# A change to a kernel

A Trainium2 kernel in raw Bass. Each change is traced through the code before it is run; then its result is given, and at the end why.

## The inputs

From the reference program:

~~~python
kernel_name = 'mk_pixart_resid_d1_seqx_r8_116e7c'
~~~

The reference program's inputs, by name, type and shape:

~~~text
x: float32 [8, 128, 256]
ctx_2048: float32 [8, 128, 256]
itok_B_779_1933: int32 [8]
L0_ffn_Wg: float32 [256, 8]
L0_ffn_W1: float32 [8, 256, 352]
L0_ffn_W3: float32 [8, 256, 352]
L0_ffn_W2: float32 [8, 352, 256]
L0_ffn_sw1: float32 [256, 352]
L0_ffn_sw3: float32 [256, 352]
L0_ffn_sw2: float32 [352, 256]
~~~

## The kernel

This version passes the check below. Parts that the changes do not touch are left out, as marked.

~~~python
from contextlib import ExitStack
import concourse.bass as bass
import numpy as np
from concourse import mybir
F32 = mybir.dt.float32
F32R = mybir.dt.float32r
BF16 = mybir.dt.bfloat16
I32 = mybir.dt.int32
U32 = mybir.dt.uint32
ALU = mybir.AluOpType
ACT = mybir.ActivationFunctionType
AX_X = mybir.AxisListType.X
P = 128
B, D = 8, 256
H, HD = 8, 16
NH = B * H
NG = NH // 4
E, C, F = 8, 128, 352
DC = D // P
FC = 3
FL = F - 2 * P
SCALE = 1.0 / (64 ** 0.5 * float(np.log(20)))
EPS = 1e-5
PART = P * D
QUERY_PARTS = (0, 0, 0, 1, 1, 1, 2)
KEY_PARTS = (0, 1, 2, 0, 1, 2, 0)
SLOTS = len(QUERY_PARTS)
KA = SLOTS * HD
KT = KA + 3
TWO_ONES = float(np.array([0x3F803F80], np.uint32).view(np.float32)[0])
NV = 4
NSTACK = 4
LAG = 16
CHUNKS = ((0, 1), (1, 2), (2, 4), (4, 6), (6, B))
LATE = {3: 6, 4: 22}
IDENT, TRI, SELV, SELS, ECOL, NUMBER = 0, P, 2 * P, 4 * P, 6 * P, 6 * P + B * E
CONST_COLS = 6 * P + B * E + B
WG = E
S1, S3, S2 = 0, DC * (F + WG), DC * (F + WG) + DC * F
SCOLS = S2 + FC * D
W1, W3, W2 = 0, DC * F, 2 * DC * F
WCOLS = W2 + FC * D
UP_HALVES = ((W1, W3), (W3, W2))
NW = 5
DW = D + 2
NO_TOKEN = 4 * B * P
LOADS = ((0, 1), (1, 2), (2, 4), (4, E))
END = NH - 1 + LAG
def steps(offset, *last):
    return [LAG + H * b + H - 1 + offset for b in range(B - len(last))] + [END + n for n in last]
WEIGH = (3, 2)
OUT_HI, OUT_COPY, OUT_LO = steps(3, 4), steps(4, 5), steps(6, 5)
PLACE_SUMS, PLACE = steps(9, 0, 5), steps(12, 1, 5)
INV, NORM = steps(13, 2, 6), steps(14, 3, 7)
STATS, TRSTD, TNORM = steps(18, 5, 6, 8), steps(19, 6, 7, 9), steps(20, 7, 8, 10)
TTURN, THI, TLOW = steps(22, 8, 9, 11), steps(23, 8, 10, 12), steps(24, 8, 10, 13)
EARLY_UPS = {END + 3: 0, END + 4: 1, END + 6: 2, END + 8: 3, END + 12: 4}
EARLY_SILU, EARLY_HIDDEN = (END + 5, END + 11), (END + 6, END + 12)
EARLY_CHOICE, EARLY_LOGITS, EARLY_EXP, EARLY_COUNT = END + 8, END + 9, END + 10, END + 11
AFTER = 14
SHARED_SPLIT = 26
SHARED_PIECES = [(n * SCOLS // 6, (n + 1) * SCOLS // 6) for n in range(6)]
VTURN = [H * b + 1 for b in range(B)]
MROW = [H * b + H + 3 for b in range(B)]
X_USERS = sorted((s, kind, b) for kind, of in (("values", VTURN), ("maxima", MROW), ("tokens", TTURN))
                 for b, s in enumerate(of))
ROUTE = ("lmax", "ldif", "cand", "first", "oh", "cum", "pos", "past", "slot", "idx", "lsum", "gate")
ROUTED = ((0, 4), (4, B))
def routed(part, step):
    return part * len(ROUTE) + ROUTE.index(step) + 1
def constants():
    c = np.zeros((P, CONST_COLS), np.float32)
    r = np.arange(P)
    token = HD * (r % H) + r // H
    c[r, IDENT + r] = 1.0
    c[:, TRI:TRI + P] = token[:, None] <= token[None, :]
    for g in range(2):
        for j in range(4):
            head = 4 * g + j
            for d in range(HD):
                c[32 * j + d, SELV + g * P + H * d + head] = 1.0
                c[32 * j + HD, SELS + g * P + H * d + head] = 1.0
    c[:, ECOL:NUMBER] = np.tile(E - np.arange(E), B)[None, :]
    c[:, NUMBER:] = P * np.arange(B)[None, :] + token[:, None]
    return c
def block_kernel(nc, x, ctx_in, lens, wg, w1, w3, w2, sw1, sw3, sw2, consts, out):
    with ExitStack() as es:
        def sb(name, shape, dt):
            return es.enter_context(nc.sbuf_tensor(name, shape, dt))
        def sem(name):
            return es.enter_context(nc.semaphore(name))
        q_dram = nc.dram_tensor("q_parts", [B, 3, HD, H, D], BF16, kind="Internal").ap()
        k_dram = nc.dram_tensor("k_parts", [B, 3, HD, H, D], BF16, kind="Internal").ap()
        xd_dram = nc.dram_tensor("expert_rows", [E * C, DW], F32, kind="Internal").ap()
        out_rows = out.rearrange("b p d -> (b p) d")
        cst = sb("cst", [P, CONST_COLS], F32)
        identb = sb("identb", [P, P], BF16)
        trib = sb("trib", [P, P], BF16)
        onesb = sb("onesb", [P, P], BF16)
        selr = sb("selr", [P, 4 * P], F32R)
        xs = sb("xs", [P, B, D], F32)
        cs = sb("cs", [P, B, D], F32)
        qf = sb("qf", [P, B, D], F32)
# ... lines 104 to 120 left out
        nmr = sb("nmr", [P, 2, H * 2], F32)
        nm3 = sb("nm3", [P, 2, 3, H * 2], BF16)
        mrow = sb("mrow", [3 * H * 2, 2, P], BF16)
        ohi = sb("ohi", [P, 2, 2 * D], F32R)
        ofull = sb("ofull", [P, 2 * D], F32)
        olo = sb("olo", [P, 2, 2 * D], F32R)
        lsums = sb("lsums", [P, D], F32)
        rinv = sb("rinv", [P, D], F32)
        units = sb("units", [P, D], F32)
        att0 = sb("att0", [P, D], F32)
        over = sb("over", [P, D], F32)
        st2 = sb("st2", [P, B, 6], F32)
        mv2 = sb("mv2", [P, B, 2], F32)
        lnv2 = sb("lnv2", [P, B], F32)
# ... lines 135 to 172 left out
        idx_s = sb("idx_s", [P, B], U32)
        bank = [es.enter_context(nc.psum_tensor(f"bank{i}", [P, 512], F32)) for i in range(8)]
        mx_bank, sc_bank, O, R, X = bank[0:3], bank[3:5], bank[5], bank[6], bank[7]
        u1_bank, u3_bank, ht_bank, y_bank = bank[0:2], bank[2:4], bank[4:6], bank[6:8]
        ld_cst, ld_len = sem("ld_cst"), sem("ld_len")
        ld_ctx = [sem(f"ld_ctx{i}") for i in range(len(CHUNKS))]
        ld_x = [sem(f"ld_x{i}") for i in range(len(CHUNKS))]
# ... lines 180 to 192 left out
        cst_copied, len_f, len_ln = sem("cst_copied"), sem("len_f"), sem("len_ln")
# ... lines 194 to 197 left out
        v_turned, v_copied = sem("v_turned"), sem("v_copied")
        scored, maxed, nm_hi, nm_rest, nm_mid, nm_lo = (
            sem(s) for s in ("scored", "maxed", "nm_hi", "nm_rest", "nm_mid", "nm_lo"))
        nm_turned, nm_row = sem("nm_turned"), sem("nm_row")
        shifted, exped, valued = sem("shifted"), sem("exped"), sem("valued")
        o_hi, o_copied, o_lo, placed, sum_ln, inverted, unit, rough, product, normed, added = (
            sem(s) for s in ("o_hi", "o_copied", "o_lo", "placed", "sum_ln", "inverted", "unit", "rough", "product",
                             "normed", "added"))
        x_stats, x_mv, x_ln, x_rstd, x2_made = (sem(s) for s in ("x_stats", "x_mv", "x_ln", "x_rstd", "x2_made"))
        x_turned, x_hi, x_lo = sem("x_turned"), sem("x_hi"), sem("x_lo")
        s_hi, s_lo = sem("s_hi"), sem("s_lo")
# ... lines 209 to 217 left out
        def ring_pass(n, size):
            return n // size + 1
# ... lines 220 to 222 left out
            def channel_major(t, b):
                return bass.AP(tensor=t.tensor, offset=t.offset + b * PART, ap=[[D, HD], [HD * D, H], [1, D]])
            def load_inputs(i):
                for b in range(*CHUNKS[i]):
                    sp.dma_start(cs[:, b, :], channel_major(ctx_in, b)).then_inc(ld_ctx[i], 16)
                    sp.dma_start(xs[:, b, :], channel_major(x, b)).then_inc(ld_x[i], 16)
            def store(parts, dram, done, ready, i):
                a, z = CHUNKS[i]
                sp.wait_ge(ready, i + 1)
                sp.dma_start(
                    bass.AP(tensor=dram.tensor, offset=a * 3 * PART, ap=[[D, P], [PART, 3 * (z - a)], [1, D]]),
                    parts[:, a:z, :, :].rearrange("p b t d -> p (b t) d")).then_inc(done[i], 16)
# ... lines 235 to 254 left out
            def load_maxima(b):
                sp.wait_ge(nm_row, b + 1)
                for t in range(3):
                    sp.dma_start(qst[KA + t:KA + t + 1, b % NSTACK].rearrange("p h (u c) -> p (h u) c", u=2),
                                 mrow[16 * t:16 * t + 16, b % 2, :]).then_inc(ld_m[b % 2], 16)
# ... lines 260 to 332 left out
        def _(pool):
            def ones_rows(first, last):
                n = kst[96:P, first:last].rearrange("p n h d -> p (n h d)").bitcast(F32)
                nc.gpsimd.memset(n, TWO_ONES).then_inc(sones_set, 1)
# ... lines 337 to 340 left out
            def rest_of_keys(i):
                a, z = CHUNKS[i]
                pool.wait_ge(k_hi, i + 1)
                nc.gpsimd.tensor_tensor(rk[:, a:z, 0:D], cs[:, a:z, :], kp[:, a:z, 0, :],
                                        ALU.subtract).then_inc(k_rest, 1)
            def low_keys(i):
                a, z = CHUNKS[i]
                pool.wait_ge(k_mid, i + 1)
                nc.gpsimd.tensor_tensor(kp[:, a:z, 2, :], rk[:, a:z, 0:D], kp[:, a:z, 1, :],
                                        ALU.subtract).then_inc(k_lo, 1)
            for i in range(3):
# ... lines 352 to 357 left out
                if i == 1:
# ... lines 359 to 362 left out
                    pool.wait_ge(pad_set, 1)
            nc.gpsimd.memset(zero[:], 0.0).then_inc(empty_set, 1)
            pool.wait_ge(empty_set, 1)
            nc.gpsimd.memset(zero[:, D:D + 1].bitcast(U32), NO_TOKEN).then_inc(empty_set, 1)
            def split_maxima(b):
                n = b % 2
                pool.wait_ge(maxed, H * (b + 1))
                if b >= 2:
                    pool.wait_ge(nm_turned, b - 1)
                nc.gpsimd.tensor_copy(nm3[:, n, 0, :], nm[:, n, :]).then_inc(nm_hi, 1)
                pool.wait_ge(nm_hi, b + 1)
                nc.gpsimd.tensor_tensor(nmr[:, n, :], nm[:, n, :], nm3[:, n, 0, :], ALU.subtract).then_inc(nm_rest, 1)
                pool.wait_ge(nm_rest, b + 1)
                nc.gpsimd.tensor_copy(nm3[:, n, 1, :], nmr[:, n, :]).then_inc(nm_mid, 1)
                pool.wait_ge(nm_mid, b + 1)
                nc.gpsimd.tensor_tensor(nm3[:, n, 2, :], nmr[:, n, :], nm3[:, n, 1, :], ALU.subtract).then_inc(nm_lo, 1)
            def add_attention(b):
                pool.wait_ge(unit, b + 1)
                pool.wait_ge(rough, b + 1)
                nc.gpsimd.tensor_tensor(over[:], units[:], att0[:], ALU.mult).then_inc(product, 1)
                nc.gpsimd.tensor_tensor(xs[:, b, :], xs[:, b, :], att0[:], ALU.add).then_inc(normed, 1)
                pool.wait_ge(product, b + 1)
                pool.wait_ge(normed, b + 1)
                nc.gpsimd.tensor_tensor(xs[:, b, :], xs[:, b, :], over[:], ALU.subtract).then_inc(added, 1)
            def low_output(b):
                pool.wait_ge(o_hi, b + 1)
                pool.wait_ge(o_copied, b + 1)
                nc.gpsimd.tensor_tensor(olo[:, b % 2, :], ofull[:], ohi[:, b % 2, :].bitcast(F32),
                                        ALU.subtract).then_inc(o_lo, 1)
            def split_shared(i):
                a, z = SHARED_PIECES[i]
                pool.wait_ge(ld_shared, 16 * 5)
                nc.gpsimd.tensor_copy(shi[:, a:z], sraw[:, a:z]).then_inc(s_hi, 1)
                pool.wait_ge(s_hi, i + 1)
                nc.gpsimd.tensor_tensor(slo[:, a:z], sraw[:, a:z], shi[:, a:z].bitcast(F32),
                                        ALU.subtract).then_inc(s_lo, 1)
            for s in range(NH + LAG + AFTER):
                for when, work in ((OUT_LO[:B - 1], low_output), (NORM[:B - 2], add_attention)):
                    if s in when:
                        work(when.index(s))
                for i, first_step in LATE.items():
                    if s == first_step + 1:
                        rest_of_keys(i)
# ... lines 406 to 423 left out
            def number(e):
                return bass.IndirectOffsetOnAxis(ap=xe[:, e, D:D + 1].bitcast(U32), axis=0)
# ... lines 426 to 443 left out
        def _(dve):
            def query_stats(i):
                a, z = CHUNKS[i]
                dve.wait_ge(ld_x[i], 16 * (z - a))
                for b in range(a, z):
                    nc.vector.bn_stats(st[:, b, :], xs[:, b, :]).then_inc(q_stats, 1)
                for b in range(a, z):
                    dve.wait_ge(q_stats, b + 1)
                    nc.vector.bn_aggr(mv[:, b, :], st[:, b, :]).then_inc(q_mv, 1)
            def queries(i):
                a, z = CHUNKS[i]
                dve.wait_ge(q_rstd, i + 1)
                dve.wait_ge(len_ln, 1)
                nc.vector.scalar_tensor_tensor(rs[:, a:z], rstd[:, a:z], SCALE, lnlen[:, a:z],
                                               ALU.mult, ALU.mult).then_inc(q_rs, 1)
                dve.wait_ge(q_rs, i + 1)
                for b in range(a, z):
                    nc.vector.tensor_scalar(qf[:, b, :], xs[:, b, :], mv[:, b, 0:1], rs[:, b:b + 1],
                                            ALU.subtract, ALU.mult).then_inc(q_made, 1)
            def rest_of_queries(i):
                a, z = CHUNKS[i]
                dve.wait_ge(q_hi, i + 1)
                nc.vector.tensor_tensor(qf[:, a:z, :], qf[:, a:z, :], qp[:, a:z, 0, :],
                                        ALU.subtract).then_inc(q_rest, 1)
            def low_queries(i):
                a, z = CHUNKS[i]
                dve.wait_ge(q_mid, i + 1)
                nc.vector.tensor_tensor(qp[:, a:z, 2, :], qf[:, a:z, :], qp[:, a:z, 1, :],
                                        ALU.subtract).then_inc(q_lo, 1)
            query_stats(0)
            dve.wait_ge(ld_len, 16)
            nc.vector.tensor_copy(lenf[:], leni[:]).then_inc(len_f, 1)
            for i in range(3):
# ... lines 477 to 481 left out
                if i == 0:
                    dve.wait_ge(ld_cst, 16)
                    nc.vector.tensor_copy(identb[:], cst[:, IDENT:IDENT + P]).then_inc(cst_copied, 1)
                    nc.vector.tensor_copy(trib[:], cst[:, TRI:TRI + P]).then_inc(cst_copied, 1)
                    nc.vector.tensor_copy(selr[:], cst[:, SELV:SELV + 4 * P]).then_inc(cst_copied, 1)
            def maximum(n):
                b, h = divmod(n, H)
                dve.wait_ge(scored, n + 1)
                if h == 0 and b >= 2:
                    dve.wait_ge(nm_lo, b - 1)
                nc.vector.tensor_reduce(nm[:, b % 2, 2 * h:2 * h + 2],
                                        mx_bank[n % 3][:].rearrange("p (u c) -> p u c", u=2),
                                        AX_X, ALU.max, negate=True).then_inc(maxed, 1)
            def normalise(b):
                dve.wait_ge(inverted, b + 1)
                if b >= 1:
                    dve.wait_ge(product, b)
                    dve.wait_ge(normed, b)
                nc.vector.scalar_tensor_tensor(units[:], R[:, D:], 0.5, rinv[:], ALU.mult, ALU.mult).then_inc(unit, 1)
                nc.vector.scalar_tensor_tensor(att0[:], R[:, 0:D], 2.0, rinv[:], ALU.mult, ALU.mult).then_inc(rough, 1)
            def add_attention(b):
                dve.wait_ge(unit, b + 1)
                dve.wait_ge(rough, b + 1)
                dve.wait_ge(added, b)
                nc.vector.tensor_tensor(over[:], units[:], att0[:], ALU.mult).then_inc(product, 1)
                nc.vector.tensor_tensor(xs[:, b, :], xs[:, b, :], att0[:], ALU.add).then_inc(normed, 1)
                dve.wait_ge(product, b + 1)
                dve.wait_ge(normed, b + 1)
                nc.vector.tensor_tensor(xs[:, b, :], xs[:, b, :], over[:], ALU.subtract).then_inc(added, 1)
            def low_output(b):
                dve.wait_ge(o_hi, b + 1)
                dve.wait_ge(o_copied, b + 1)
                nc.vector.tensor_tensor(olo[:, b % 2, :], ofull[:], ohi[:, b % 2, :].bitcast(F32),
                                        ALU.subtract).then_inc(o_lo, 1)
            def token_stats(b):
                dve.wait_ge(added, b + 1)
                nc.vector.bn_stats(st2[:, b, :], xs[:, b, :]).then_inc(x_stats, 1)
                dve.wait_ge(x_stats, b + 1)
                nc.vector.bn_aggr(mv2[:, b, :], st2[:, b, :]).then_inc(x_mv, 1)
            def token_norm(b):
                dve.wait_ge(x_rstd, b + 1)
                nc.vector.tensor_scalar(x2[:, b, 0:D], xs[:, b, :], mv2[:, b, 0:1], rstd2[:, b:b + 1],
                                        ALU.subtract, ALU.mult).then_inc(x2_made, 1)
            def low_tokens(b):
                dve.wait_ge(x_hi, b + 1)
                nc.vector.tensor_tensor(xlo[:, b].rearrange("p c t -> p (c t)"), X[:, 0:D],
                                        xhi[:, b].rearrange("p c t -> p (c t)").bitcast(F32),
                                        ALU.subtract).then_inc(x_lo, 1)
            def choose(part):
                a, z = ROUTED[part]
# ... lines 532 to 561 left out
            def weigh_tokens(part):
                a, z = ROUTED[part]
                dve.wait_ge(route_exp, part + 1)
                nc.vector.tensor_reduce(lsum[:, a:z], lexp[:, a:z, :], AX_X, ALU.add).then_inc(route, 1)
                dve.wait_ge(route, routed(part, "lsum"))
                nc.vector.reciprocal(gate[:, a:z], lsum[:, a:z]).then_inc(route, 1)
                dve.wait_ge(route, routed(part, "gate"))
                nc.vector.tensor_copy(x2[:, a:z, D + 1:DW], gate[:, a:z].unsqueeze(2)).then_inc(numbered, 1)
            def shared_hidden(b):
                dve.wait_ge(silu_done, b + 1)
                nc.vector.tensor_tensor(hs[:, b, 0:F], u3_bank[b % 2][:, 0:F], sig[:, b % 2, :],
                                        ALU.mult).then_inc(h_made, 1)
            for s in range(NH + LAG + AFTER):
                if s < NH:
# ... lines 576 to 582 left out
                        rest_of_queries(i)
                    if s == first_step + 6:
                        low_queries(i)
                if s == OUT_LO[B - 1]:
                    low_output(B - 1)
                for when, work in ((NORM, normalise), (STATS, token_stats), (TNORM, token_norm), (TLOW, low_tokens)):
                    if s in when:
                        work(when.index(s))
                if s in NORM[B - 2:]:
                    add_attention(NORM.index(s))
                if s in EARLY_HIDDEN:
                    i = 2 * EARLY_HIDDEN.index(s)
                    dve.wait_ge(shifted, NH)
# ... lines 596 to 599 left out
            nc.vector.memset(hs[:, :, F:], 0.0).then_inc(hpad_set, 1)
            nc.vector.tensor_copy(x2[:, :, D:D + 1].bitcast(U32), cst[:, NUMBER:].unsqueeze(2)).then_inc(numbered, 1)
            find_rows(0)
            weigh_tokens(0)
            for b in range(4, B):
                shared_hidden(b)
            def shared_low(b):
                dve.wait_ge(h_hi, b + 1)
                nc.vector.tensor_tensor(hTlo[:, b % 2], ht_bank[b % 2][:, 0:FC * P], hThi[:, b % 2].bitcast(F32),
                                        ALU.subtract).then_inc(h_lo, 1)
            def shared_add(b):
                dve.wait_ge(down_done, b + 1)
                nc.vector.tensor_tensor(xs[:, b, :], y_bank[b % 2][:, 0:D], xs[:, b, :],
                                        ALU.add).then_inc(shared_added, 1)
            def expert_low(e, k):
                a, z = UP_HALVES[k]
                dve.wait_ge(ew_hi, 2 * (e - 1) + k + 1)
                if e >= 3:
                    dve.wait_ge(e_up, e - 1)
                nc.vector.tensor_tensor(elo[e % 2][:, a:z], wts[e % NW][:, a:z], ehi[e % 2][:, a:z].bitcast(F32),
                                        ALU.subtract).then_inc(ew_lo, 1)
            def rows_low(e):
                dve.wait_ge(xe_hi, e + 1)
                if e >= 3:
                    dve.wait_ge(e_up, e - 1)
                nc.vector.tensor_tensor(hTlo[:, e % 2, 0:D], y_bank[e % 2][:, 0:D], hThi[:, e % 2, 0:D].bitcast(F32),
                                        ALU.subtract).then_inc(xe_lo, 1)
            def expert_hidden(e):
                dve.wait_ge(e_silu, e + 1)
                if e >= 2:
                    dve.wait_ge(eh_turned, e - 1)
                nc.vector.tensor_tensor(he[:, e % 2, 0:F], u3_bank[e % 2][:, 0:F], sig[:, e % 2, :],
                                        ALU.mult).then_inc(e_h, 1)
            def expert_hT(e):
                dve.wait_ge(eh_turned, e + 1)
                if e >= 2:
                    dve.wait_ge(e_down, e - 1)
                nc.vector.tensor_copy(hTe[:, e % 2, :], ht_bank[e % 2][:, 0:FC * P]).then_inc(eh_copied, 1)
            def expert_out(e):
                dve.wait_ge(gathered[e], 16)
                dve.wait_ge(e_down, e + 1)
                nc.vector.scalar_tensor_tensor(res[:, e, :], y_bank[(e + 1) % 2][:, 0:D], xe[:, e, D + 1:DW],
                                               res[:, e, :], ALU.mult, ALU.add).then_inc(e_out, 1)
# ... lines 643 to 671 left out
        def _(act):
            nc.scalar.preload_act_table_set("natural_log_exp_and_others")
            act.wait_ge(eps_set, 1)
            def split_keys(i):
                a, z = CHUNKS[i]
                act.wait_ge(ld_ctx[i], 16 * (z - a))
                nc.scalar.copy(kp[:, a:z, 0, :], cs[:, a:z, :]).then_inc(k_hi, 1)
            def mid_keys(i):
                a, z = CHUNKS[i]
                act.wait_ge(k_rest, i + 1)
                nc.scalar.copy(kp[:, a:z, 1, :], rk[:, a:z, 0:D]).then_inc(k_mid, 1)
            def query_rstd(i):
                a, z = CHUNKS[i]
                act.wait_ge(q_mv, z)
                nc.scalar.activation(lnv[:, a:z], mv[:, a:z, 1], ACT.Ln, bias=epst[:, 0:1]).then_inc(q_ln, 1)
                act.wait_ge(q_ln, i + 1)
                nc.scalar.activation(rstd[:, a:z], lnv[:, a:z], ACT.Exp, scale=-0.5).then_inc(q_rstd, 1)
            def high_queries(i):
                a, z = CHUNKS[i]
                act.wait_ge(q_made, z)
                nc.scalar.copy(qp[:, a:z, 0, :], qf[:, a:z, :]).then_inc(q_hi, 1)
            def mid_queries(i):
                a, z = CHUNKS[i]
                act.wait_ge(q_rest, i + 1)
                nc.scalar.copy(qp[:, a:z, 1, :], qf[:, a:z, :]).then_inc(q_mid, 1)
            def values(b):
                act.wait_ge(v_turned, b + 1)
                if b == 0:
                    act.wait_ge(ones_set, 1)
                if b >= NV:
                    act.wait_ge(valued, 2 * (b - NV) + 2)
                nc.scalar.copy(vext[:, b % NV, :, :, 0:HD],
                               X[:, 0:2 * P].rearrange("p (c d h) -> p c h d", c=2, h=H)).then_inc(v_copied, 1)
# ... lines 705 to 714 left out
            def maxima_rows(b):
                act.wait_ge(nm_turned, b + 1)
                if b >= 2:
                    act.wait_ge(ld_m[b % 2], 48 * (b // 2))
                nc.scalar.copy(mrow[:, b % 2, :], X[0:48, 0:P // 2].bitcast(BF16)).then_inc(nm_row, 1)
            def exponentials(n):
                g = n // 4
                act.wait_ge(shifted, n + 1)
                if g >= 2:
                    act.wait_ge(valued, g - 1)
                nc.scalar.activation(pt[:, g % 2, n % 4, :], sc_bank[n % 2][:], ACT.Exp).then_inc(exped, 1)
            def high_output(b):
                act.wait_ge(valued, 2 * b + 2)
                if b >= 2:
                    act.wait_ge(placed, b - 1)
                nc.scalar.copy(ohi[:, b % 2, :], O[:]).then_inc(o_hi, 1)
            def copy_output(b):
                if b >= 1:
                    act.wait_ge(o_lo, b)
                nc.scalar.copy(ofull[:], O[:]).then_inc(o_copied, 1)
            def invert_sums(b):
                act.wait_ge(placed, b + 1)
                nc.scalar.activation(lsums[:], R[:, D:], ACT.Ln).then_inc(sum_ln, 1)
                act.wait_ge(sum_ln, b + 1)
                if b >= 1:
                    act.wait_ge(unit, b)
                    act.wait_ge(rough, b)
                nc.scalar.activation(rinv[:], lsums[:], ACT.Exp, scale=-1.0).then_inc(inverted, 1)
            def token_rstd(b):
                act.wait_ge(x_mv, b + 1)
                nc.scalar.activation(lnv2[:, b:b + 1], mv2[:, b, 1:2], ACT.Ln, bias=epst[:, 0:1]).then_inc(x_ln, 1)
                act.wait_ge(x_ln, b + 1)
                nc.scalar.activation(rstd2[:, b:b + 1], lnv2[:, b:b + 1], ACT.Exp, scale=-0.5).then_inc(x_rstd, 1)
            def high_tokens(b):
                act.wait_ge(x_turned, b + 1)
                nc.scalar.copy(xhi[:, b].rearrange("p c t -> p (c t)"), X[:, 0:D]).then_inc(x_hi, 1)
            def expose(part):
                a, z = ROUTED[part]
                act.wait_ge(route, routed(part, "ldif"))
                nc.scalar.activation(lexp[:, a:z, :], ldif[:, a:z, :], ACT.Exp).then_inc(route_exp, 1)
            def shared_silu(b):
                act.wait_ge(up_done, b + 1)
                if b >= 2:
                    act.wait_ge(h_made, b - 1)
                nc.scalar.activation(sig[:, b % 2, :], u1_bank[b % 2][:, 0:F], ACT.Silu).then_inc(silu_done, 1)
            def shared_logits(b):
                act.wait_ge(up_done, b + 1)
                nc.scalar.copy(lg[:, b, :], u1_bank[b % 2][:, F:F + E]).then_inc(lg_copied, 1)
            for s in range(NH + LAG + AFTER):
# ... lines 764 to 777 left out
                        high_queries(i)
                    if s == first_step + 5:
                        mid_queries(i)
                for when, work in ((OUT_HI, high_output), (OUT_COPY, copy_output), (INV, invert_sums),
                                     (TRSTD, token_rstd), (THI, high_tokens)):
                    if s in when:
                        work(when.index(s))
                if s == EARLY_SILU[1]:
# ... lines 786 to 801 left out
            def expert_high(e, k):
                a, z = UP_HALVES[k]
                act.wait_ge(ld_w[e % NW], 16 * 4 * ring_pass(e, NW))
                if e < 3:
                    act.wait_ge(up_done, B)
                else:
                    act.wait_ge(e_up, e - 1)
                nc.scalar.copy(ehi[e % 2][:, a:z], wts[e % NW][:, a:z]).then_inc(ew_hi, 1)
            def shared_high(b):
                act.wait_ge(h_turned, b + 1)
                if b >= 2:
                    act.wait_ge(down_done, b - 1)
                nc.scalar.copy(hThi[:, b % 2], ht_bank[b % 2][:, 0:FC * P]).then_inc(h_hi, 1)
# ... lines 815 to 821 left out
            def expert_rows(e):
                act.wait_ge(xe_turned, e + 1)
                if e == 0:
                    nc.scalar.copy(xdT, y_bank[0][:, 0:D]).then_inc(xe_hi, 1)
                    return
                if e < 3:
                    act.wait_ge(down_done, B)
                else:
                    act.wait_ge(e_up, e - 1)
                nc.scalar.copy(hThi[:, e % 2, 0:D], y_bank[e % 2][:, 0:D]).then_inc(xe_hi, 1)
            def expert_silu(e):
                act.wait_ge(e_up, e + 1)
                if e >= 2:
                    act.wait_ge(e_h, e - 1)
                nc.scalar.activation(sig[:, e % 2, :], u1_bank[e % 2][:, 0:F], ACT.Silu).then_inc(e_silu, 1)
# ... lines 837 to 847 left out
        def _(pe):
            ident = cst[:, IDENT:IDENT + P]
            pe.wait_ge(ld_cst, 16)
            def x_free(kind, b):
                n = next(i for i, u in enumerate(X_USERS) if u[1:] == (kind, b))
                if n:
                    _, last, k = X_USERS[n - 1]
                    pe.wait_ge({"values": v_copied, "maxima": nm_row, "tokens": x_lo}[last], k + 1)
            def turn_values(b):
                a, z = CHUNKS[chunk_of[b]]
                pe.wait_ge(ld_ctx[chunk_of[b]], 16 * (z - a))
                x_free("values", b)
                for c in range(2):
                    mm = nc.tensor.transpose(X[:, c * P:(c + 1) * P], cs[:, b, c * P:(c + 1) * P], ident)
                mm.then_inc(v_turned, 1)
            pe.wait_ge(cst_copied, 3)
            pe.wait_ge(sones_set, 2)
            def scores(n):
                b, h = divmod(n, H)
                s = b % NSTACK
                if h == 0:
                    pe.wait_ge(ld_st[s], 16 * 10 * ring_pass(b, NSTACK))
                if n >= 3:
                    pe.wait_ge(maxed, n - 2)
                for u in range(2):
                    mm = nc.tensor.matmul(mx_bank[n % 3][:, u * D:(u + 1) * D], qst[0:KA, s, h, u * P:(u + 1) * P],
                                          kst[0:KA, s, h, :], start=True, stop=True)
                mm.then_inc(scored, 1)
            def turn_maxima(b):
                pe.wait_ge(nm_lo, b + 1)
                x_free("maxima", b)
                nc.tensor.transpose(X[0:48, 0:P // 2].bitcast(BF16),
                                    nm3[:, b % 2].rearrange("p t u -> p (t u)"), identb[:]).then_inc(nm_turned, 1)
            def shifted_scores(n):
                b, h = divmod(n, H)
                s = b % NSTACK
                if h == 0:
                    pe.wait_ge(ld_m[b % 2], 48 * ring_pass(b, 2))
                if n >= 2:
                    pe.wait_ge(exped, n - 1)
                for c in range(2):
                    mm = nc.tensor.matmul(sc_bank[n % 2][:, c * D:(c + 1) * D], kst[0:KT, s, h, c * P:(c + 1) * P],
                                          qst[0:KT, s, h, :], start=True, stop=True)
                mm.then_inc(shifted, 1)
            def weigh_values(g, c):
                b, u = divmod(g, 2)
                pe.wait_ge(exped, 4 * g + 4)
                if u == 0 and b >= 1:
                    pe.wait_ge(o_copied, b)
                    pe.wait_ge(o_hi, b)
                for j in range(4):
                    mm = nc.tensor.matmul(O[32 * j:32 * j + 32, u * D:(u + 1) * D],
                                          vext[:, b % NV, c, 4 * u + j, :], pt[:, g % 2, j, c * D:(c + 1) * D],
                                          start=(c == 0), stop=(c == 1), skip_group_check=True)
                if c == 1:
                    mm.then_inc(valued, 1)
            def place(b, w):
                pe.wait_ge(o_lo, b + 1)
                if w == 1 and b >= 1:
                    pe.wait_ge(rough, b)
                for g in range(2):
                    for k, part in enumerate((ohi, olo)):
                        mm = nc.tensor.matmul(R[:, w * D:(w + 1) * D],
                                              selr[:, (2 * w + g) * P:(2 * w + g + 1) * P],
                                              part[:, b % 2, g * D:(g + 1) * D],
                                              start=(g == 0 and k == 0), stop=(g == 1 and k == 1))
                if w == 0:
                    mm.then_inc(placed, 1)
            def turn_tokens(b):
                pe.wait_ge(x2_made, b + 1)
                x_free("tokens", b)
                for c in range(DC):
                    mm = nc.tensor.transpose(X[:, c * P:(c + 1) * P], x2[:, b, c * P:(c + 1) * P], ident)
                mm.then_inc(x_turned, 1)
            def weights(t, base, width, c, n):
                return t[:, base + c * width:base + c * width + n]
            def shared_up(b):
# ... lines 925 to 933 left out
                for c in range(DC):
                    for xpart, parts in ((xhi, (shi, slo)), (xlo, (shi,))):
                        for part in parts:
# ... lines 937 to 939 left out
                            mm = nc.tensor.matmul(u3, xpart[:, b, c, :], weights(part, S3, F, c, F), start=a, stop=z)
                mm.then_inc(up_done, 1)
            def count_tokens(part):
                a, z = ROUTED[part]
                pe.wait_ge(route, routed(part, "oh"))
                if part == 0:
                    pe.wait_ge(ones_set, 2)
                    pe.wait_ge(rough, B)
                    pe.wait_ge(unit, B)
                counts = y_bank[part]
                nc.tensor.matmul(counts[:, E * a:E * z], trib[:], oh[:, a:z, :].rearrange("p b e -> p (b e)"),
                                 start=True, stop=False, skip_group_check=True)
                for b in range(z - 1):
                    n = max(a, b + 1)
                    mm = nc.tensor.matmul(counts[:, E * n:E * z].rearrange("p (b e) -> p b e", e=E),
                                          onesb[:], oh[:, b:b + 1, :].broadcast_to([P, z - n, E]),
                                          start=False, stop=(b == z - 2), skip_group_check=True)
                mm.then_inc(pos_done, 1)
            for s in range(NH + LAG + AFTER):
                if s < NH:
# ... lines 960 to 967 left out
                    b, half = divmod(s - LAG - 4 * u - 3 - WEIGH[u], H)
                    if half < 2 and 0 <= b < B:
                        weigh_values(2 * b + u, half)
                if s in PLACE_SUMS:
                    place(PLACE_SUMS.index(s), 1)
                if s in PLACE:
                    place(PLACE.index(s), 0)
                if s in TTURN:
                    turn_tokens(TTURN.index(s))
                if s in EARLY_UPS:
# ... lines 978 to 982 left out
            def turn_hidden(b):
                pe.wait_ge(h_made, b + 1)
                if b == 0:
                    pe.wait_ge(hpad_set, 1)
                if b >= 2:
                    pe.wait_ge(h_lo, b - 1)
                for c in range(FC):
                    mm = nc.tensor.transpose(ht_bank[b % 2][:, c * P:(c + 1) * P], hs[:, b, c * P:(c + 1) * P], ident)
                mm.then_inc(h_turned, 1)
# ... lines 992 to 1012 left out
            def turn_rows(e):
                pe.wait_ge(ld_xe[next(i for i, (a, z) in enumerate(LOADS) if a <= e < z)], 16)
                if e < 2:
                    pe.wait_ge(shared_added, B - 1 + e)
                if e >= 5:
                    pe.wait_ge(e_out, e - 4)
                for c in range(DC):
                    mm = nc.tensor.transpose(y_bank[e % 2][:, c * P:(c + 1) * P], xe[:, e, c * P:(c + 1) * P], ident)
                mm.then_inc(xe_turned, 1)
# ... lines 1022 to 1046 left out
            def turn_expert_hidden(e):
                pe.wait_ge(e_h, e + 1)
                if e == 0:
                    pe.wait_ge(hpad_set, 2)
                if e >= 2:
                    pe.wait_ge(eh_copied, e - 1)
                else:
                    pe.wait_ge(h_lo, B)
                for c in range(FC):
                    mm = nc.tensor.transpose(ht_bank[e % 2][:, c * P:(c + 1) * P], he[:, e % 2, c * P:(c + 1) * P],
                                             ident)
                mm.then_inc(eh_turned, 1)
            def expert_down(e):
                pe.wait_ge(eh_copied, e + 1)
                if e + 3 < E:
                    pe.wait_ge(xe_lo, e + 3)
                else:
                    pe.wait_ge(e_out, e - 1)
                for c in range(FC):
                    rows = P if c < 2 else FL
                    mm = nc.tensor.matmul(y_bank[(e + 1) % 2][:, 0:D], hTe[0:rows, e % 2, c * P:(c + 1) * P],
                                          wts[e % NW][0:rows, W2 + c * D:W2 + (c + 1) * D],
                                          start=(c == 0), stop=(c == FC - 1))
                mm.then_inc(e_down, 1)
# ... lines 1071 to 1083 left out
def kernel(x, ctx_2048, itok_B_779_1933, L0_ffn_Wg, L0_ffn_W1, L0_ffn_W3, L0_ffn_W2, L0_ffn_sw1, L0_ffn_sw3,
# ... lines 1085 to 1093 left out
    for name, a in given.items():
        a = np.ascontiguousarray(a)
        arrays[f"in_{name}"] = a
        args.append(nc.dram_tensor(f"in_{name}", a.shape, mybir.dt.from_np(a.dtype), kind="ExternalInput").ap())
    out = nc.dram_tensor("out", (B, P, D), F32, kind="ExternalOutput").ap()
# ... lines 1099 to 1102 left out
~~~

## The check

Each version is built for the chip and then run in the instruction-level simulator with its race detector on. The run must end, and the outputs must be finite and agree with the reference within bounds. A version can fail by a data race, a semaphore race, a deadlock, NaN or inf, wrong values, a read of memory that it has not written, or a refusal by the build. The simulator fills memory that was never written with NaN and refuses most reads of bytes that still belong to an earlier tile.

## Change 1, to the kernel above

~~~diff
--- before.py
+++ after.py
@@ -33,8 +33,8 @@
 LAG = 16
 CHUNKS = ((0, 1), (1, 2), (2, 4), (4, 6), (6, B))
 LATE = {3: 6, 4: 22}
-IDENT, TRI, SELV, SELS, ECOL, NUMBER = 0, P, 2 * P, 4 * P, 6 * P, 6 * P + B * E
-CONST_COLS = 6 * P + B * E + B
+IDENT, TRI, ECOL, NUMBER = 0, P, 2 * P, 2 * P + B * E
+CONST_COLS = 2 * P + B * E + B
 WG = E
 S1, S3, S2 = 0, DC * (F + WG), DC * (F + WG) + DC * F
 SCOLS = S2 + FC * D
@@ -49,11 +49,10 @@
 def steps(offset, *last):
     return [LAG + H * b + H - 1 + offset for b in range(B - len(last))] + [END + n for n in last]
 WEIGH = (3, 2)
-OUT_HI, OUT_COPY, OUT_LO = steps(3, 4), steps(4, 5), steps(6, 5)
-PLACE_SUMS, PLACE = steps(9, 0, 5), steps(12, 1, 5)
-INV, NORM = steps(13, 2, 6), steps(14, 3, 7)
-STATS, TRSTD, TNORM = steps(18, 5, 6, 8), steps(19, 6, 7, 9), steps(20, 7, 8, 10)
-TTURN, THI, TLOW = steps(22, 8, 9, 11), steps(23, 8, 10, 12), steps(24, 8, 10, 13)
+OUT_COPY, OUT_TURN, OUT_SCALE = steps(3), steps(5, 4), steps(6, 5)
+OUT_BACK, OUT_ADD = steps(8, 0, 6), steps(9, 1, 7)
+STATS, TRSTD, TNORM = steps(10, 1, 7), steps(11, 2, 8), steps(12, 3, 9)
+TTURN, THI, TLOW = steps(14, 5, 10), steps(15, 5, 11), steps(16, 6, 12)
 EARLY_UPS = {END + 3: 0, END + 4: 1, END + 6: 2, END + 8: 3, END + 12: 4}
 EARLY_SILU, EARLY_HIDDEN = (END + 5, END + 11), (END + 6, END + 12)
 EARLY_CHOICE, EARLY_LOGITS, EARLY_EXP, EARLY_COUNT = END + 8, END + 9, END + 10, END + 11
@@ -74,12 +73,6 @@
     token = HD * (r % H) + r // H
     c[r, IDENT + r] = 1.0
     c[:, TRI:TRI + P] = token[:, None] <= token[None, :]
-    for g in range(2):
-        for j in range(4):
-            head = 4 * g + j
-            for d in range(HD):
-                c[32 * j + d, SELV + g * P + H * d + head] = 1.0
-                c[32 * j + HD, SELS + g * P + H * d + head] = 1.0
     c[:, ECOL:NUMBER] = np.tile(E - np.arange(E), B)[None, :]
     c[:, NUMBER:] = P * np.arange(B)[None, :] + token[:, None]
     return c
@@ -97,7 +90,6 @@
         identb = sb("identb", [P, P], BF16)
         trib = sb("trib", [P, P], BF16)
         onesb = sb("onesb", [P, P], BF16)
-        selr = sb("selr", [P, 4 * P], F32R)
         xs = sb("xs", [P, B, D], F32)
         cs = sb("cs", [P, B, D], F32)
         qf = sb("qf", [P, B, D], F32)
@@ -121,14 +113,9 @@
         nmr = sb("nmr", [P, 2, H * 2], F32)
         nm3 = sb("nm3", [P, 2, 3, H * 2], BF16)
         mrow = sb("mrow", [3 * H * 2, 2, P], BF16)
-        ohi = sb("ohi", [P, 2, 2 * D], F32R)
-        ofull = sb("ofull", [P, 2 * D], F32)
-        olo = sb("olo", [P, 2, 2 * D], F32R)
-        lsums = sb("lsums", [P, D], F32)
-        rinv = sb("rinv", [P, D], F32)
-        units = sb("units", [P, D], F32)
-        att0 = sb("att0", [P, D], F32)
-        over = sb("over", [P, D], F32)
+        osum = sb("osum", [P, 2, 2 * D], F32)
+        rinv = sb("rinv", [P, 2, 2 * H], F32)
+        att = sb("att", [P, 2, 2, P], F32)
         st2 = sb("st2", [P, B, 6], F32)
         mv2 = sb("mv2", [P, B, 2], F32)
         lnv2 = sb("lnv2", [P, B], F32)
@@ -173,6 +160,7 @@
         idx_s = sb("idx_s", [P, B], U32)
         bank = [es.enter_context(nc.psum_tensor(f"bank{i}", [P, 512], F32)) for i in range(8)]
         mx_bank, sc_bank, O, R, X = bank[0:3], bank[3:5], bank[5], bank[6], bank[7]
+        turned_out, back = R[:].rearrange("p (u h e) -> p u h e", u=2, h=H), X[:, D:]
         u1_bank, u3_bank, ht_bank, y_bank = bank[0:2], bank[2:4], bank[4:6], bank[6:8]
         ld_cst, ld_len = sem("ld_cst"), sem("ld_len")
         ld_ctx = [sem(f"ld_ctx{i}") for i in range(len(CHUNKS))]
@@ -200,9 +188,8 @@
             sem(s) for s in ("scored", "maxed", "nm_hi", "nm_rest", "nm_mid", "nm_lo"))
         nm_turned, nm_row = sem("nm_turned"), sem("nm_row")
         shifted, exped, valued = sem("shifted"), sem("exped"), sem("valued")
-        o_hi, o_copied, o_lo, placed, sum_ln, inverted, unit, rough, product, normed, added = (
-            sem(s) for s in ("o_hi", "o_copied", "o_lo", "placed", "sum_ln", "inverted", "unit", "rough", "product",
-                             "normed", "added"))
+        o_copied, o_turned, inverted, scaled, o_back, added = (
+            sem(s) for s in ("o_copied", "o_turned", "inverted", "scaled", "o_back", "added"))
         x_stats, x_mv, x_ln, x_rstd, x2_made = (sem(s) for s in ("x_stats", "x_mv", "x_ln", "x_rstd", "x2_made"))
         x_turned, x_hi, x_lo = sem("x_turned"), sem("x_hi"), sem("x_lo")
         s_hi, s_lo = sem("s_hi"), sem("s_lo")
@@ -376,19 +363,6 @@
                 nc.gpsimd.tensor_copy(nm3[:, n, 1, :], nmr[:, n, :]).then_inc(nm_mid, 1)
                 pool.wait_ge(nm_mid, b + 1)
                 nc.gpsimd.tensor_tensor(nm3[:, n, 2, :], nmr[:, n, :], nm3[:, n, 1, :], ALU.subtract).then_inc(nm_lo, 1)
-            def add_attention(b):
-                pool.wait_ge(unit, b + 1)
-                pool.wait_ge(rough, b + 1)
-                nc.gpsimd.tensor_tensor(over[:], units[:], att0[:], ALU.mult).then_inc(product, 1)
-                nc.gpsimd.tensor_tensor(xs[:, b, :], xs[:, b, :], att0[:], ALU.add).then_inc(normed, 1)
-                pool.wait_ge(product, b + 1)
-                pool.wait_ge(normed, b + 1)
-                nc.gpsimd.tensor_tensor(xs[:, b, :], xs[:, b, :], over[:], ALU.subtract).then_inc(added, 1)
-            def low_output(b):
-                pool.wait_ge(o_hi, b + 1)
-                pool.wait_ge(o_copied, b + 1)
-                nc.gpsimd.tensor_tensor(olo[:, b % 2, :], ofull[:], ohi[:, b % 2, :].bitcast(F32),
-                                        ALU.subtract).then_inc(o_lo, 1)
             def split_shared(i):
                 a, z = SHARED_PIECES[i]
                 pool.wait_ge(ld_shared, 16 * 5)
@@ -397,9 +371,6 @@
                 nc.gpsimd.tensor_tensor(slo[:, a:z], sraw[:, a:z], shi[:, a:z].bitcast(F32),
                                         ALU.subtract).then_inc(s_lo, 1)
             for s in range(NH + LAG + AFTER):
-                for when, work in ((OUT_LO[:B - 1], low_output), (NORM[:B - 2], add_attention)):
-                    if s in when:
-                        work(when.index(s))
                 for i, first_step in LATE.items():
                     if s == first_step + 1:
                         rest_of_keys(i)
@@ -483,7 +454,6 @@
                     dve.wait_ge(ld_cst, 16)
                     nc.vector.tensor_copy(identb[:], cst[:, IDENT:IDENT + P]).then_inc(cst_copied, 1)
                     nc.vector.tensor_copy(trib[:], cst[:, TRI:TRI + P]).then_inc(cst_copied, 1)
-                    nc.vector.tensor_copy(selr[:], cst[:, SELV:SELV + 4 * P]).then_inc(cst_copied, 1)
             def maximum(n):
                 b, h = divmod(n, H)
                 dve.wait_ge(scored, n + 1)
@@ -492,27 +462,22 @@
                 nc.vector.tensor_reduce(nm[:, b % 2, 2 * h:2 * h + 2],
                                         mx_bank[n % 3][:].rearrange("p (u c) -> p u c", u=2),
                                         AX_X, ALU.max, negate=True).then_inc(maxed, 1)
-            def normalise(b):
+            def scale_output(b):
+                n = b % 2
+                dve.wait_ge(o_turned, b + 1)
+                nc.vector.reciprocal(rinv[:, n, :].rearrange("p (u h) -> p u h", u=2),
+                                     turned_out[:, :, :, HD]).then_inc(inverted, 1)
                 dve.wait_ge(inverted, b + 1)
-                if b >= 1:
-                    dve.wait_ge(product, b)
-                    dve.wait_ge(normed, b)
-                nc.vector.scalar_tensor_tensor(units[:], R[:, D:], 0.5, rinv[:], ALU.mult, ALU.mult).then_inc(unit, 1)
-                nc.vector.scalar_tensor_tensor(att0[:], R[:, 0:D], 2.0, rinv[:], ALU.mult, ALU.mult).then_inc(rough, 1)
+                if b >= 2:
+                    dve.wait_ge(o_back, b - 1)
+                nc.vector.tensor_tensor(
+                    att[:, n].rearrange("p u (d h) -> p u h d", h=H),
+                    turned_out[:, :, :, 0:HD],
+                    rinv[:, n, :].rearrange("p (u h) -> p u h", u=2).unsqueeze(3).broadcast_to([P, 2, H, HD]),
+                    ALU.mult).then_inc(scaled, 1)
             def add_attention(b):
-                dve.wait_ge(unit, b + 1)
-                dve.wait_ge(rough, b + 1)
-                dve.wait_ge(added, b)
-                nc.vector.tensor_tensor(over[:], units[:], att0[:], ALU.mult).then_inc(product, 1)
-                nc.vector.tensor_tensor(xs[:, b, :], xs[:, b, :], att0[:], ALU.add).then_inc(normed, 1)
-                dve.wait_ge(product, b + 1)
-                dve.wait_ge(normed, b + 1)
-                nc.vector.tensor_tensor(xs[:, b, :], xs[:, b, :], over[:], ALU.subtract).then_inc(added, 1)
-            def low_output(b):
-                dve.wait_ge(o_hi, b + 1)
-                dve.wait_ge(o_copied, b + 1)
-                nc.vector.tensor_tensor(olo[:, b % 2, :], ofull[:], ohi[:, b % 2, :].bitcast(F32),
-                                        ALU.subtract).then_inc(o_lo, 1)
+                dve.wait_ge(o_back, b + 1)
+                nc.vector.tensor_tensor(xs[:, b, :], back, xs[:, b, :], ALU.add).then_inc(added, 1)
             def token_stats(b):
                 dve.wait_ge(added, b + 1)
                 nc.vector.bn_stats(st2[:, b, :], xs[:, b, :]).then_inc(x_stats, 1)
@@ -583,13 +548,9 @@
                         rest_of_queries(i)
                     if s == first_step + 6:
                         low_queries(i)
-                if s == OUT_LO[B - 1]:
-                    low_output(B - 1)
-                for when, work in ((NORM, normalise), (STATS, token_stats), (TNORM, token_norm), (TLOW, low_tokens)):
+                for when, work in ((OUT_SCALE, scale_output), (OUT_ADD, add_attention), (STATS, token_stats), (TNORM, token_norm), (TLOW, low_tokens)):
                     if s in when:
                         work(when.index(s))
-                if s in NORM[B - 2:]:
-                    add_attention(NORM.index(s))
                 if s in EARLY_HIDDEN:
                     i = 2 * EARLY_HIDDEN.index(s)
                     dve.wait_ge(shifted, NH)
@@ -723,23 +684,11 @@
                 if g >= 2:
                     act.wait_ge(valued, g - 1)
                 nc.scalar.activation(pt[:, g % 2, n % 4, :], sc_bank[n % 2][:], ACT.Exp).then_inc(exped, 1)
-            def high_output(b):
+            def copy_output(b):
                 act.wait_ge(valued, 2 * b + 2)
                 if b >= 2:
-                    act.wait_ge(placed, b - 1)
-                nc.scalar.copy(ohi[:, b % 2, :], O[:]).then_inc(o_hi, 1)
-            def copy_output(b):
-                if b >= 1:
-                    act.wait_ge(o_lo, b)
-                nc.scalar.copy(ofull[:], O[:]).then_inc(o_copied, 1)
-            def invert_sums(b):
-                act.wait_ge(placed, b + 1)
-                nc.scalar.activation(lsums[:], R[:, D:], ACT.Ln).then_inc(sum_ln, 1)
-                act.wait_ge(sum_ln, b + 1)
-                if b >= 1:
-                    act.wait_ge(unit, b)
-                    act.wait_ge(rough, b)
-                nc.scalar.activation(rinv[:], lsums[:], ACT.Exp, scale=-1.0).then_inc(inverted, 1)
+                    act.wait_ge(o_turned, b - 1)
+                nc.scalar.copy(osum[:, b % 2, :], O[:]).then_inc(o_copied, 1)
             def token_rstd(b):
                 act.wait_ge(x_mv, b + 1)
                 nc.scalar.activation(lnv2[:, b:b + 1], mv2[:, b, 1:2], ACT.Ln, bias=epst[:, 0:1]).then_inc(x_ln, 1)
@@ -778,8 +727,7 @@
                         high_queries(i)
                     if s == first_step + 5:
                         mid_queries(i)
-                for when, work in ((OUT_HI, high_output), (OUT_COPY, copy_output), (INV, invert_sums),
-                                     (TRSTD, token_rstd), (THI, high_tokens)):
+                for when, work in ((OUT_COPY, copy_output), (TRSTD, token_rstd), (THI, high_tokens)):
                     if s in when:
                         work(when.index(s))
                 if s == EARLY_SILU[1]:
@@ -860,7 +808,7 @@
                 for c in range(2):
                     mm = nc.tensor.transpose(X[:, c * P:(c + 1) * P], cs[:, b, c * P:(c + 1) * P], ident)
                 mm.then_inc(v_turned, 1)
-            pe.wait_ge(cst_copied, 3)
+            pe.wait_ge(cst_copied, 2)
             pe.wait_ge(sones_set, 2)
             def scores(n):
                 b, h = divmod(n, H)
@@ -894,25 +842,28 @@
                 pe.wait_ge(exped, 4 * g + 4)
                 if u == 0 and b >= 1:
                     pe.wait_ge(o_copied, b)
-                    pe.wait_ge(o_hi, b)
                 for j in range(4):
                     mm = nc.tensor.matmul(O[32 * j:32 * j + 32, u * D:(u + 1) * D],
                                           vext[:, b % NV, c, 4 * u + j, :], pt[:, g % 2, j, c * D:(c + 1) * D],
                                           start=(c == 0), stop=(c == 1), skip_group_check=True)
                 if c == 1:
                     mm.then_inc(valued, 1)
-            def place(b, w):
-                pe.wait_ge(o_lo, b + 1)
-                if w == 1 and b >= 1:
-                    pe.wait_ge(rough, b)
-                for g in range(2):
-                    for k, part in enumerate((ohi, olo)):
-                        mm = nc.tensor.matmul(R[:, w * D:(w + 1) * D],
-                                              selr[:, (2 * w + g) * P:(2 * w + g + 1) * P],
-                                              part[:, b % 2, g * D:(g + 1) * D],
-                                              start=(g == 0 and k == 0), stop=(g == 1 and k == 1))
-                if w == 0:
-                    mm.then_inc(placed, 1)
+            def turn_output(b):
+                pe.wait_ge(o_copied, b + 1)
+                if b >= 1:
+                    pe.wait_ge(scaled, b)
+                for u in range(2):
+                    for g in range(2):
+                        mm = nc.tensor.transpose(R[:, (2 * u + g) * P:(2 * u + g + 1) * P],
+                                                 osum[:, b % 2, g * D + u * P:g * D + (u + 1) * P], ident)
+                mm.then_inc(o_turned, 1)
+            def turn_back(b):
+                pe.wait_ge(scaled, b + 1)
+                if b >= 1:
+                    pe.wait_ge(added, b)
+                for u in range(2):
+                    mm = nc.tensor.transpose(back[:, u * P:(u + 1) * P], att[:, b % 2, u, :], ident)
+                mm.then_inc(o_back, 1)
             def turn_tokens(b):
                 pe.wait_ge(x2_made, b + 1)
                 x_free("tokens", b)
@@ -944,8 +895,7 @@
                 pe.wait_ge(route, routed(part, "oh"))
                 if part == 0:
                     pe.wait_ge(ones_set, 2)
-                    pe.wait_ge(rough, B)
-                    pe.wait_ge(unit, B)
+                    pe.wait_ge(scaled, B)
                 counts = y_bank[part]
                 nc.tensor.matmul(counts[:, E * a:E * z], trib[:], oh[:, a:z, :].rearrange("p b e -> p (b e)"),
                                  start=True, stop=False, skip_group_check=True)
@@ -968,10 +918,10 @@
                     b, half = divmod(s - LAG - 4 * u - 3 - WEIGH[u], H)
                     if half < 2 and 0 <= b < B:
                         weigh_values(2 * b + u, half)
-                if s in PLACE_SUMS:
-                    place(PLACE_SUMS.index(s), 1)
-                if s in PLACE:
-                    place(PLACE.index(s), 0)
+                if s in OUT_TURN:
+                    turn_output(OUT_TURN.index(s))
+                if s in OUT_BACK:
+                    turn_back(OUT_BACK.index(s))
                 if s in TTURN:
                     turn_tokens(TTURN.index(s))
                 if s in EARLY_UPS:
~~~

### Trace

1. The hunks in order.
 - Constants: SELV and SELS go, and CONST_COLS shrinks.
 - Schedule: OUT_COPY, OUT_TURN, OUT_SCALE, OUT_BACK and OUT_ADD replace the old lists, and STATS through TLOW move.
 - `constants()` and `selr`: the selector matrices are dropped.
 - Buffers: `ohi`, `ofull`, `olo`, `lsums`, `rinv`, `units`, `att0`, `over` become `osum`, `rinv`, `att`.
 - PSUM: `turned_out` is a view of R (bank 6); `back` is `X[:, D:]` (bank 7, columns 256 to 511).
 - Semaphores: eleven become six.
 - GpSimd: `add_attention` and `low_output` are removed, with their loop.
 - VectorE: the `selr` copy goes, `scale_output` is new, `add_attention` reads `back`.
 - ScalarE: one `copy_output` into `osum`; `invert_sums` is gone.
 - TensorE: `cst_copied` 3 becomes 2; the `o_hi` wait goes; `turn_output` and `turn_back` replace `place`; `count_tokens` waits on `scaled`.

2. Constants and `cst_copied`. Two increments remain, for `identb` and `trib`, and the wait is for 2. `ident` comes from `cst` under `ld_cst`. ECOL is now 256, after IDENT (0 to 127) and TRI (128 to 255); NUMBER is 320 and CONST_COLS 328. The columns fit without overlap.

3. The step numbers, from `16 + 8b + 7 + offset` and END = 79.
 - OUT_COPY: 26, 34, ..., 82. OUT_TURN: 28, ..., 76, then 83. OUT_SCALE: 29, ..., 77, then 84.
 - OUT_BACK: 31, 39, 47, 55, 63, 71, 79, 85. OUT_ADD: 32, ..., 72, 80, 86.
 - TTURN: 37, ..., 77, 84, 89. THI: 38, ..., 78, 84, 90. TLOW: 39, ..., 79, 85, 91.
 - VTURN: 1, 9, ..., 33, 41, ..., 57. MROW: 11, 19, 27, 35, ..., 67.
 The loop runs to step 93, so every call happens.

4. Is there a cycle of waits? For b=0, `weigh_values(1, 1)` falls at PE step 26, the copy at ACT step 26, `turn_output` at 28, `scale_output` at 29, `turn_back` at 31, the add at 32. For b=7 the chain is 82, 83, 84, 85, 86, then stats 86, rstd 87, norm 88, turn 89. At b=6 the add and the stats share step 80, with OUT_ADD earlier in the tuple. Each producer comes at or before its consumer, so the printed chain does not close on itself.

5. Does the arithmetic hold? O has row 32j+d and columns g*256 + query. Transposing `osum[:, b % 2, g * D + u * P:...]` into R column block 2u+g puts query on partitions and column 128(2u+g)+32j+d. The view "u h e" then gives head 4g+j and e = d, with the sum at e = HD = 16, where the old SELS also took it. `att` is laid out as d*H+h, and its transpose lands at partition H*d+h, the token order of `constants()`. The old result, 2·v·r − (0.5·s·r)(2·v·r), was v·r up to a correction of r. The values agree.

6. Operands and reuse. The multiply has one PSUM input (`turned_out`) and one SBUF input (`rinv`), as the Trainium skill's PSUM page permits for VectorE; `back` plus `xs` is the same shape of case. Transposes are fp32, [128,128], into PSUM. `osum` slot b%2 is reused after `o_turned` ≥ b-1; `att` after `o_back` ≥ b-1; R after `scaled` ≥ b, which follows both reads of R. `o_copied` alone guards O, since only one ACT read remains. These reuses are closed.

7. Removed GpSimd work: the only writer of `added` is now VectorE, one increment per b, with `token_stats(b)` waiting for b+1. `count_tokens` part 0 writes bank 6 after `scaled` ≥ 8, the last reader of R. No semaphore has two unordered producers here.

8. Now `back` in bank 7. Who else uses that bank? Under the name `X` (as `y_bank[1]` the bank is used again after the step loop), `turn_values` and `turn_tokens` write `X[:, 0:256]`, `turn_maxima` writes `X[0:48, 0:64]`; ACT reads them in `values`, `maxima_rows`, `high_tokens`, and VectorE in `low_tokens`. The `x_free` chain orders those against each other. X_USERS is unchanged and lists only "values", "maxima", "tokens", so `back` is outside the chain. The columns are disjoint, so no bytes are overwritten. Bytes are not the whole rule: the skill's PSUM page says TensorE and VectorE or ScalarE collide in the same bank and 32-partition quadrant even at disjoint columns, reads included. All these accesses cover at least quadrant 0.

9. First trip. At PE step 31 `turn_back(0)` writes bank 7. At VectorE step 32 `add_attention(0)` waits `o_back` ≥ 1 and reads it. At PE step 33 `turn_values(4)` writes bank 7 again, waiting on `ld_ctx` and, through `x_free`, on `nm_row` ≥ 3 for the maxima turn at step 27. Neither is signalled by the add. Can another PE wait stand in? `scores(33)` needs only `maxed` ≥ 31, that is `maximum(30)`; if it is issued about its own step, that precedes the add at step 32. The placement of `scores` and `maximum` is partly in left-out lines, but the printed waits give PE no `added` ≥ 1 until `turn_back(1)` at step 39. The read of `back` and the write by `turn_values(4)` appear unordered.

10. Does `turn_back` guard the opposite side? At step 39 `turn_back(1)` waits `scaled` ≥ 2 (VectorE step 37) and `added` ≥ 1 (step 32). `turn_tokens(0)` wrote X at 37; `low_tokens(0)` reads `X[:, 0:D]` at VectorE step 39 and signals `x_lo`. `turn_back(1)` has no `x_lo` wait; the first PE wait on `x_lo` ≥ 1 is `turn_values(5)` at step 41. In-order VectorE work at step 37 says nothing of step 39. So a TensorE write and a VectorE read of one bank are again unordered. A middle trip, b=4 at step 63 against `low_tokens(3)` at 63, repeats it. At the end, `turn_back(7)` and `low_tokens(6)` both fall at step 85, with `scaled` ≥ 8 from step 84 and `added` ≥ 7 from step 80 as the only guards.

11. Could VectorE and ScalarE collide as readers too? `add_attention(0)` at step 32 may meet an ACT read of X by `values(4)` after step 33, since `v_turned` does not wait for the add. It is the same hole from a third side.

12. Weighing: arithmetic, slot reuse and the wait chain hold. The fault is that bank 7 gained a tenant in `back` that the `x_free` chain does not know, so TensorE writes and VectorE reads of one bank lack an order, first seen around steps 31 to 33 and plainly at step 39. The forecast is a PSUM bank conflict reported as a race. The doubt is whether the detector counts disjoint columns of one bank.

Verdict before the run: it fails with a data race (chance of passing: 30 in 100).

### Result

The version failed with a data race.

~~~text
PsumBankConflict: PSUM bank conflict (core 0): DVE READ(bank7) and the earlier PE WRITE(bank7) both use PSUM bank 7, partitions 0-31, and nothing orders them: the earlier instruction is PE instruction #145 and engine DVE is only synchronized with PE instructions through #139.
Prior Instruction I-1842 :  PE Matmult out=[dt.float32@bank7_set+128:[[512, 128], [1, 128]]] in=[dt.float32@cst_set:[[328, 128], [1, 128]], dt.float32@cs_set+1152:[[2048, 128], [1, 128]]] start_tensor_calc=True stop_tensor_calc=True is_transpose=True tile_size=(128, 128) tile_position=(0, 0)  update:S[v_turned]++1
Current Instruction I-696 : DVE TensorTensor wait:S[o_back]>=1 out=[dt.float32@xs_set:[[2048, 128], [1, 256]]] in=[dt.float32@bank7_set+256:[[512, 128], [1, 256]], dt.float32@xs_set:[[2048, 128], [1, 256]]] op=AluOpType.add  update:S[added]++1
~~~

## Trying a fix

Step 9 found it: PE #145, turn_values(4) (cs_set+1152, v_turned), and the DVE add reading bank7_set+256 are unordered, since DVE is synchronized only through #139. Putting `back` into X_USERS, released by `added`, orders this pair and the pairs of steps 10 and 11.

~~~diff
--- before.py
+++ after.py
@@ -62,5 +62,6 @@
 VTURN = [H * b + 1 for b in range(B)]
 MROW = [H * b + H + 3 for b in range(B)]
-X_USERS = sorted((s, kind, b) for kind, of in (("values", VTURN), ("maxima", MROW), ("tokens", TTURN))
+X_USERS = sorted((s, kind, b) for kind, of in (("values", VTURN), ("maxima", MROW), ("tokens", TTURN),
+                                               ("outputs", OUT_BACK))
                  for b, s in enumerate(of))
 ROUTE = ("lmax", "ldif", "cand", "first", "oh", "cum", "pos", "past", "slot", "idx", "lsum", "gate")
@@ -801,5 +802,5 @@
                 if n:
                     _, last, k = X_USERS[n - 1]
-                    pe.wait_ge({"values": v_copied, "maxima": nm_row, "tokens": x_lo}[last], k + 1)
+                    pe.wait_ge({"values": v_copied, "maxima": nm_row, "tokens": x_lo, "outputs": added}[last], k + 1)
             def turn_values(b):
                 a, z = CHUNKS[chunk_of[b]]
@@ -860,6 +861,5 @@
             def turn_back(b):
                 pe.wait_ge(scaled, b + 1)
-                if b >= 1:
-                    pe.wait_ge(added, b)
+                x_free("outputs", b)
                 for u in range(2):
                     mm = nc.tensor.transpose(back[:, u * P:(u + 1) * P], att[:, b % 2, u, :], ident)
~~~

The four kinds never share a step, so the sorted list matches PE order, and each write to bank 7 waits for the previous tenant's last read. The new risk is deadlock: turn_back(1) waits at step 39 for low_tokens(0) in VectorE's step 39, and turn_back(7) does so at 85. This holds if the left-out scores precede turn_back within a step, which is likely. A separate hidden fault remains possible. Chance of passing: 85 in 100.

The patched version passed the check.

The pass confirms that the listed waits close the reported conflict and complete without a deadlock; the patched version was not run on a chip. It cures the fault and keeps the change whole. Given up is overlap of `turn_values(4)` with the add, and of `turn_back(1)` with `low_tokens(0)`. Explicit waits in the functions that write `X` would also do. The forecast guessed that the left-out scores come before `turn_back`. The calls of `turn_values` and `turn_maxima` are left out too, so that the sorted list matches PE order rests on their being made at the steps of `VTURN` and `MROW`.

## Why change 1 failed

The rule that decides the case is on the Trainium skill's PSUM page: two engines may not use one bank and 32-partition quadrant at once, whichever columns they touch. Before the change the `x_free` chain held all three uses of `X`, and R had its own waits. On a chip the fault would do harm if the accesses overlap: the page reports `PSUM_COLLISION` and wrong data.

The trace in hindsight. Step 9 decided it, and the run settled the doubt of step 12: disjoint columns of one bank count. Step 8 says "X_USERS is unchanged"; only its expression is. It is built from `TTURN`, whose first entry moved from 45 to 37, so the token entries changed; the three kinds did not.

Step 9 leaned on the left-out placement of `scores` and `maximum`. Its "until `turn_back(1)` at step 39" holds for a direct wait only: `turn_tokens(0)` at step 37 waits for `x2_made` ≥ 1, which follows `added` ≥ 1 through the statistics. That is still after `turn_values(4)` at step 33. Step 10's pair, `turn_back` against `low_tokens`, and step 11's reader pair were not reported; the patched version orders both through the longer chain.

To carry over. When a change gives an existing PSUM bank a new user, even at unused columns, list every engine's access to the 32-partition quadrants of that bank which the new user touches, and check that the waits order each new write and read against the accesses of the other engines there.
